# A change to a kernel

A Trainium2 kernel in Tile. Each change is traced through the code before it is run; then its result is given, and at the end why.

## The inputs

The reference program's inputs, by name, type and shape:

~~~text
x: float32 [64, 128, 256]
ctx_1024: float32 [64, 128, 256]
mask_BxS2_ik0: int32 [64, 128]
g_xattn: float32 [1]
g_ffn: float32 [1]
L0_xattn_Wq: float32 [256, 256]
L0_xattn_bq: float32 [256]
L0_xattn_Wk: float32 [256, 256]
L0_xattn_bk: float32 [256]
L0_xattn_Wv: float32 [256, 256]
L0_xattn_bv: float32 [256]
L0_ffn_Wg: float32 [8, 256]
L0_ffn_W1: float32 [8, 512, 256]
L0_ffn_W2: float32 [8, 256, 512]
L0_ffn_W3: float32 [8, 512, 256]
~~~

## The kernel

This version passes the check below. Parts that the changes do not touch are left out, as marked.

~~~python
import math
from contextlib import ExitStack
import concourse.bass as bass
import concourse.tile as tile
from concourse import bass_isa, mybir
from concourse._compat import with_exitstack
from concourse.masks import make_identity
# ... lines 8 to 13 stand in the diff
AX = mybir.AxisListType
PSUM = bass.MemoryType.PSUM
DRAM = bass.MemoryType.DRAM
P = 128
B, S, D = 64, 128, 256
N = B * S
H, DH = 16, 16
E, HID = 8, 512
CAP = N // E
GB = 4
NG = B // GB
GT = GB * S
ROW = D + E
EPS = 1e-5
SCALE = 1.0 / math.sqrt(10.0)
FAR = 16384.0
@with_exitstack
def gated_xattn_moe_kernel(
    ctx: ExitStack,
    tc: tile.TileContext,
    x: bass.AP,
    ctxT: bass.AP,
    mask: bass.AP,
    g_xattn: bass.AP,
    g_ffn: bass.AP,
    wq: bass.AP,
    bq: bass.AP,
    wk: bass.AP,
    bk: bass.AP,
    wv: bass.AP,
    bv: bass.AP,
    wg: bass.AP,
    w1: bass.AP,
    w2: bass.AP,
    w3: bass.AP,
    consts: bass.AP,
    out: bass.AP,
):
    nc = tc.nc
# ... lines 53 to 80 stand in the diff
    nc.vector.memset(ones_bf, 1.0)
    before = cp.tile([P, P], F32, name="before")
    nc.gpsimd.memset(before, 1.0)
    nc.gpsimd.affine_select(
        out=before, in_=before, compare_op=ALU.is_gt, fill=0.0, base=0,
        pattern=[[1, P]], channel_multiplier=-1,
    )
    before_bf = cp.tile([P, P], BF16, name="before_bf")
# ... lines 89 to 96 stand in the diff
        w1_sb = wp.tile([P, 2, HID], F32, name="w1_sb", tag="w1")
        w3_sb = wp.tile([P, 2, HID], F32, name="w3_sb", tag="w3")
        w2_sb = wp.tile([P, HID // P, D], F32, name="w2_sb", tag="w2")
        nc.sync.dma_start(out=w1_sb, in_=w1[e])
        nc.sync.dma_start(out=w3_sb, in_=w3[e])
        nc.sync.dma_start(out=w2_sb, in_=w2[e])
        wts[e] = (w1_sb, w3_sb, w2_sb)
    def split_expert(e):
        pairs = []
        for i, t in enumerate(wts.pop(e)):
            h = wp.tile(list(t.shape), F32R, name=f"wh{i}", tag=f"wh{i}")
            l = wp.tile(list(t.shape), F32R, name=f"wl{i}", tag=f"wl{i}")
            for c in range(2):
                cs = slice(c * t.shape[1] // 2, (c + 1) * t.shape[1] // 2)
                nc.scalar.copy(h[:, cs], t[:, cs])
# ... lines 112 to 306 stand in the diff
    lo = cp.tile([P, E, B], BF16, name="lo")
    hi = cp.tile([P, E, B], BF16, name="hi")
    it8 = cp.tile([P, E], BF16, name="it8")
    it128w = cp.tile([P, P, 16], BF16, name="it128w")
    tile0 = cp.tile([P, B], BF16, name="tile0")
    part = cp.tile([P, 1], F32, name="part")
    with tc.tile_pool(name="sel", bufs=1) as sl, tc.tile_pool(
        name="sel2", bufs=2
    ) as sl2, tc.tile_pool(name="ps_sel", bufs=1, space=PSUM) as ps_sel, tc.tile_pool(
        name="ps_cnt", bufs=2, space=PSUM
    ) as ps_cnt:
        nc.gpsimd.iota(it8, pattern=[[1, E]], base=0, channel_multiplier=0,
                       allow_small_or_imprecise_dtypes=True)
        nc.gpsimd.iota(it128w, pattern=[[1, P], [0, 16]], base=0, channel_multiplier=0,
                       allow_small_or_imprecise_dtypes=True)
        nc.gpsimd.iota(tile0, pattern=[[P, B]], base=0, channel_multiplier=0,
                       allow_small_or_imprecise_dtypes=True)
        nc.gpsimd.iota(part, pattern=[[0, 1]], base=0, channel_multiplier=1,
                       allow_small_or_imprecise_dtypes=True)
        carry = sl.tile([P, E, B], F32, name="carry")
        nc.gpsimd.memset(carry, 1.0)
        nc.gpsimd.memset(carry[:, :, 0:1], 0.0)
        def wide(t):
            return t.unsqueeze(2).to_broadcast([P, E, B])
        top = sl.tile([P, E], F32, name="top")
        nc.vector.tensor_reduce(top, scores, AX.X, ALU.max)
        gtop = sl.tile([P, E], F32, name="gtop")
        nc.gpsimd.partition_all_reduce(gtop, top, P, bass_isa.ReduceOp.max)
        ex = sl.tile([P, E, B], F32, name="ex")
        nc.vector.tensor_tensor(ex, scores, wide(gtop), ALU.subtract)
        nc.scalar.activation(ex, ex, AF.Exp)
        exT = sl.tile([P, B, E], F32, name="exT")
        nc.scalar.copy(exT, ex.rearrange("p e t -> p t e"))
        nc.sync.dma_start(
            out=table[:, D:ROW].rearrange("(t p) e -> p t e", p=P), in_=exT
        )
        def reached(thr):
            cmp = sl2.tile([P, E, B], F32, name="cmp", tag="cmp")
            nc.vector.tensor_tensor(cmp, scores, wide(thr), ALU.is_ge)
            own = sl2.tile([P, E], F32, name="own", tag="own")
            nc.vector.tensor_reduce(own, cmp, AX.X, ALU.add)
            cnt = ps_cnt.tile([P, E], F32, name="cnt", tag="cnt")
            nc.tensor.matmul(cnt, ones, own, start=True, stop=True)
            return cnt
        zero = sl.tile([P, E], F32, name="zero")
        nc.vector.memset(zero, 0.0)
        cnt = reached(zero)
        thr = sl.tile([P, E], I32, name="thr")
        nc.vector.tensor_scalar(thr, cnt, CAP - 0.5, -1.0, ALU.is_lt, ALU.mult)
        for bit in range(30, -1, -1):
            cand = sl2.tile([P, E], I32, name="cand", tag="cand")
            nc.vector.tensor_scalar(cand, thr, 1 << bit, None, ALU.bitwise_xor)
            cnt = reached(cand.bitcast(F32))
            flip = sl2.tile([P, E], I32, name="flip", tag="flip")
            nc.vector.tensor_scalar(
                flip, cnt, CAP - 0.5, float(1 << bit), ALU.is_ge, ALU.mult
# ... lines 363 to 365 left out
        above = sl.tile([P, E, B], BF16, name="above")
        nc.vector.tensor_tensor(above, scores, wide(thr_f), ALU.is_gt)
        on = sl.tile([P, E, B], BF16, name="on")
        nc.vector.tensor_tensor(on, scores, wide(thr_f), ALU.is_equal)
        def ranks(sel, name):
            flat = sel.rearrange("p e t -> p (e t)")
            own = ps_sel.tile([P, E * B], F32, name=f"own_{name}")
            nc.tensor.matmul(own, before_bf, flat, start=True, stop=True)
            tot = ps_sel.tile([P, E * B], F32, name=f"tot_{name}")
            nc.tensor.matmul(tot, ones_bf, flat, start=True, stop=True)
            inc = sl.tile([P, E, B], F32, name=f"inc_{name}")
            incf = inc.rearrange("p e t -> p (e t)")
            nc.vector.tensor_tensor_scan(
                incf, carry.rearrange("p e t -> p (e t)"), tot, 0.0, ALU.mult, ALU.add
            )
            rank = sl.tile([P, E, B], F32, name=f"rank_{name}")
            rankf = rank.rearrange("p e t -> p (e t)")
            nc.vector.tensor_tensor(rankf, incf, tot, ALU.subtract)
            nc.vector.tensor_tensor(rankf, rankf, own, ALU.add)
# ... lines 385 to 388 left out
        nc.vector.tensor_copy(n_above, inc_a[:, :, B - 1])
        nc.vector.tensor_tensor(rank_o, rank_o, wide(n_above), ALU.add)
        def flat(t):
            return t.rearrange("p e t -> p (e t)")
        pos = sl.tile([P, E, B], F32, name="pos")
        nc.vector.scalar_tensor_tensor(
            flat(rank_a), flat(rank_a), FAR, flat(above), ALU.subtract, ALU.mult
        )
        nc.vector.scalar_tensor_tensor(
            flat(rank_o), flat(rank_o), FAR, flat(on), ALU.subtract, ALU.mult
        )
        nc.vector.scalar_tensor_tensor(
            flat(pos), flat(rank_a), FAR, flat(rank_o), ALU.add, ALU.add
        )
        exs = sl.tile([P, E, B], F32, name="exs")
        nc.vector.scalar_tensor_tensor(
            flat(exs), flat(pos), CAP - 0.5, flat(ex), ALU.is_lt, ALU.mult
        )
        zown = sl.tile([P, E], F32, name="zown")
        nc.vector.tensor_reduce(zown, exs, AX.X, ALU.add)
        z = ps_cnt.tile([P, E], F32, name="z", tag="cnt")
        nc.tensor.matmul(z, ones, zown, start=True, stop=True)
        nc.vector.reciprocal(tg_over_z, z)
        nc.vector.tensor_scalar(tg_over_z, tg_over_z, tg[:, 1:2], None, ALU.mult)
        pos_i = sl.tile([P, E, B], I32, name="pos_i")
        nc.vector.tensor_copy(pos_i, pos)
        hi_i = sl.tile([P, E, B], I32, name="hi_i")
        nc.vector.tensor_scalar(hi_i, pos_i, 7, None, ALU.logical_shift_right)
        lo_i = sl.tile([P, E, B], I32, name="lo_i")
# ... lines 418 to 420 left out
    NT = CAP // P
    HT = NT // 2
    NH = HID // P
    HW = HT * P
    with tc.tile_pool(name="idx", bufs=2) as ip, tc.tile_pool(
        name="hot", bufs=2
    ) as op, tc.tile_pool(name="rows", bufs=2 * NT) as rp, tc.tile_pool(
        name="ffn", bufs=2
    ) as fp, tc.tile_pool(name="ybuf", bufs=4) as yp, tc.tile_pool(
        name="ps_idx", bufs=1, space=PSUM
    ) as ps_idx, tc.tile_pool(name="ps_x", bufs=1, space=PSUM) as ps_x, tc.tile_pool(
        name="ps_h", bufs=2, space=PSUM
    ) as ps_h, tc.tile_pool(name="ps_y", bufs=2, space=PSUM) as ps_y:
        def gather(e):
            hot_hi = op.tile([P, B, NT], BF16, name="hot_hi", tag="hot_hi")
            nc.vector.tensor_tensor(
                hot_hi,
                hi[:, e, :].unsqueeze(2).to_broadcast([P, B, NT]),
                it8.unsqueeze(1).to_broadcast([P, B, NT]),
                ALU.is_equal,
            )
            val = op.tile([P, B, 2, NT], BF16, name="val", tag="val")
            nc.vector.tensor_tensor(
                val[:, :, 0, :], hot_hi,
                tile0.unsqueeze(2).to_broadcast([P, B, NT]), ALU.mult,
            )
            nc.vector.tensor_scalar(val[:, :, 1, :], hot_hi, part, None, ALU.mult)
            ps = ps_idx.tile([P, 2 * NT], F32, name="ps_i", tag="idx")
            LB = 16
            for q in range(B // LB):
                hot = op.tile([P, P, LB], BF16, name="hot_lo", tag="hot_lo")
                nc.vector.tensor_tensor(
                    hot,
                    lo[:, e, LB * q : LB * (q + 1)].unsqueeze(1).to_broadcast([P, P, LB]),
                    it128w[:, :, :LB],
                    ALU.is_equal,
                )
                for t in range(LB):
                    b = LB * q + t
                    nc.tensor.matmul(
                        ps, hot[:, :, t], val[:, b].rearrange("p a h -> p (a h)"),
                        start=(b == 0), stop=(b == B - 1),
                    )
            both = ip.tile([P, 2 * NT], F32, name="both", tag="both")
            nc.vector.tensor_copy(both, ps)
            idx = ip.tile([P, NT], I32, name="idx", tag="idx")
            nc.vector.tensor_tensor(idx, both[:, :NT], both[:, NT:], ALU.add)
            rows = []
            for t in range(NT):
                row = rp.tile([P, ROW], F32, name="row", tag="row")
                nc.gpsimd.indirect_dma_start(
                    out=row, out_offset=None, in_=table,
                    in_offset=bass.IndirectOffsetOnAxis(ap=idx[:, t : t + 1], axis=0),
                )
                rows.append(row)
            return idx, rows
        def turn(rows, half):
            mine = rows[half * HT : (half + 1) * HT]
            xh = fp.tile([P, 2, HW], F32R, name="xh", tag="xh")
            xl = fp.tile([P, 2, HW], F32R, name="xl", tag="xl")
            for c in range(2):
                ps = ps_x.tile([P, HW], F32, name="ps_xt", tag="xt")
                for t in range(HT):
                    nc.tensor.transpose(
                        ps[:, t * P : (t + 1) * P], mine[t][:, c * P : (c + 1) * P], ident
                    )
                nc.scalar.copy(xh[:, c, :], ps)
                nc.vector.tensor_tensor(xl[:, c, :], ps, xh[:, c, :].bitcast(F32), ALU.subtract)
            return xh, xl
        def up(w, x2):
# ... lines 491 to 494 left out
            for k in range(NH):
                ks = slice(k * P, (k + 1) * P)
                p1 = ps_h.tile([P, HW], F32, name="p1", tag="p1")
                p3 = ps_h.tile([P, HW], F32, name="p3", tag="p3")
                for ps, wh, wl in ((p1, w1h, w1l), (p3, w3h, w3l)):
                    n = 0
                    for a, b in ((wh, xh), (wl, xh), (wh, xl)):
                        for c in range(2):
                            nc.tensor.matmul(
                                ps, a[:, c, ks], b[:, c, :], start=(n == 0), stop=(n == 5)
# ... lines 505 to 508 left out
                hf = fp.tile([P, HW], F32, name="hf", tag="hf")
                nc.vector.tensor_tensor(hf, act, p3, ALU.mult)
                nc.scalar.copy(hh[:, k, :], hf)
                nc.vector.tensor_tensor(hl[:, k, :], hf, hh[:, k, :].bitcast(F32), ALU.subtract)
            return hh, hl
        def down(e, half, idx, rows, w, h2):
            w2h, w2l = w[2]
            hh, hl = h2
            for t in range(HT):
                n = half * HT + t
                py = ps_y.tile([P, D], F32, name="py", tag="py")
                i = 0
                for a, b in ((hh, w2h), (hl, w2h), (hh, w2l)):
                    for k in range(NH):
                        nc.tensor.matmul(
                            py, a[:, k, t * P : (t + 1) * P], b[:, k, :],
                            start=(i == 0), stop=(i == 3 * NH - 1),
                        )
                        i += 1
                y = yp.tile([P, D], F32, name="y", tag="y")
                nc.vector.tensor_scalar(
                    y, py, rows[n][:, D + e : D + e + 1], tg_over_z[:, e : e + 1],
                    ALU.mult, ALU.mult,
                )
                nc.gpsimd.indirect_dma_start(
                    out=out,
                    out_offset=bass.IndirectOffsetOnAxis(ap=idx[:, n : n + 1], axis=0),
                    in_=y, in_offset=None, compute_op=ALU.add,
                )
        ready = gather(0)
        w = split_expert(0)
        pend = None
        for e in range(E):
            idx, rows = ready
            for half in range(2):
                x2 = turn(rows, half)
                h2 = up(w, x2)
                if half == 0 and e + 1 < E:
                    load_expert(e + 1)
                    ready = gather(e + 1)
                    wn = split_expert(e + 1)
                if pend is not None:
                    down(*pend)
                pend = (e, half, idx, rows, w, h2)
            if e + 1 < E:
# ... lines 554 to 568 stand in the diff
    import concourse.bacc as bacc
    from concourse.bass_utils import run_bass_kernel_spmd
    v = {k: np.asarray(a) for k, a in inputs.items()}
    def halves(a):
        return a.reshape(*a.shape[:-2], a.shape[-2] // P, P, a.shape[-1]).swapaxes(-3, -2)
    ctx = v["ctx_1024"].reshape(NG, GB, S, 2, P).transpose(0, 4, 3, 1, 2).reshape(NG, P, 2, GT)
    given = {
        "x": v["x"].reshape(N, D),
        "ctxT": ctx,
        "mask": v["mask_BxS2_ik0"].reshape(1, N),
# ... lines 579 to 587 stand in the diff
        "w1": halves(v["L0_ffn_W1"].swapaxes(1, 2)),
        "w2": halves(v["L0_ffn_W2"].swapaxes(1, 2)),
        "w3": halves(v["L0_ffn_W3"].swapaxes(1, 2)),
        "consts": _consts(np, ml_dtypes),
    }
    nc = bacc.Bacc("TRN2", target_bir_lowering=False, num_devices=1)
    arrays, args = {}, []
    for name, a in given.items():
        a = np.ascontiguousarray(a)
        arrays[f"in_{name}"] = a
        args.append(
            nc.dram_tensor(
                f"in_{name}", a.shape, mybir.dt.from_np(a.dtype), kind="ExternalInput"
            ).ap()
        )
    args.append(nc.dram_tensor("out_0", (N, D), F32, kind="ExternalOutput").ap())
    with tile.TileContext(nc) as tc:
        gated_xattn_moe_kernel(tc, *args)
    r = run_bass_kernel_spmd(nc, [arrays], core_ids=[0])
    return np.asarray(r.results[0]["out_0"]).reshape(B, S, D)
~~~

## The check

Each version is built for the chip and then run in the instruction-level simulator with its race detector on. The run must end, and the outputs must be finite and agree with the reference within bounds. A version can fail by a data race, a semaphore race, a deadlock, NaN or inf, wrong values, a read of memory that it has not written, or a refusal by the build. The simulator fills memory that was never written with NaN and refuses most reads of bytes that still belong to an earlier tile. Tile gives a tile its slot at its first write; tiles of one tag take their slots in the order in which the code first writes them, while other ready work may be reordered; a deadlock over slots is found when the kernel is built.

## Change 1, to the kernel above

~~~diff
--- before.py
+++ after.py
@@ -8,6 +8,7 @@
 F32 = mybir.dt.float32
 F32R = mybir.dt.float32r
 BF16 = mybir.dt.bfloat16
+F16 = mybir.dt.float16
 I32 = mybir.dt.int32
 AF = mybir.ActivationFunctionType
 ALU = mybir.AluOpType
@@ -53,28 +54,9 @@
     cp = ctx.enter_context(tc.tile_pool(name="const", bufs=1))
     dram = ctx.enter_context(tc.tile_pool(name="dram", bufs=1, space=DRAM))
     table = dram.tile([N, ROW], F32, name="table")
-    cst = cp.tile([P, 3], F32, name="cst")
-    nc.sync.dma_start(out=cst, in_=consts)
-    wq_sb = cp.tile([P, 2, D], F32, name="wq_sb")
-    wk_sb = cp.tile([P, 2, D], F32, name="wk_sb")
-    wv_sb = cp.tile([P, 2, D], F32, name="wv_sb")
-    for t, src in ((wq_sb, wq), (wk_sb, wk), (wv_sb, wv)):
-        nc.scalar.dma_start(out=t, in_=src.rearrange("(c p) d -> p c d", p=P))
-    wg_sb = cp.tile([P, 2, E], F32, name="wg_sb")
-    nc.scalar.dma_start(out=wg_sb, in_=wg)
-    bq_sb = cp.tile([P, 2], F32, name="bq_sb")
-    nc.scalar.dma_start(out=bq_sb, in_=bq)
-    bk_sb = cp.tile([P, 2], F32, name="bk_sb")
-    nc.scalar.dma_start(out=bk_sb, in_=bk)
-    bv_sb = cp.tile([P, D], F32, name="bv_sb")
-    nc.scalar.dma_start(out=bv_sb, in_=bv.to_broadcast([P, D]))
-    gates = cp.tile([P, 2], F32, name="gates")
-    nc.scalar.dma_start(out=gates[:, 0:1], in_=g_xattn.to_broadcast([P, 1]))
-    nc.scalar.dma_start(out=gates[:, 1:2], in_=g_ffn.to_broadcast([P, 1]))
-    tg = cp.tile([P, 2], F32, name="tg")
-    nc.scalar.activation(tg, gates, AF.Tanh)
     ident = cp.tile([P, P], F32, name="ident")
     make_identity(nc, ident)
+    tg = cp.tile([P, 2], F32, name="tg")
     ones = cp.tile([P, P], F32, name="ones")
     nc.vector.memset(ones, 1.0)
     ones_bf = cp.tile([P, P], BF16, name="ones_bf")
@@ -89,8 +71,6 @@
     nc.vector.tensor_copy(before_bf, before)
     neg_half = cp.tile([P, GB], F32, name="neg_half")
     nc.vector.memset(neg_half, -0.5)
-    bqs = cp.tile([P, 2], F32, name="bqs")
-    nc.vector.tensor_scalar(bqs, bq_sb, SCALE, None, ALU.mult)
     scores = cp.tile([P, E, B], F32, name="scores")
     wts = {}
     def load_expert(e):
@@ -112,195 +92,437 @@
                 nc.gpsimd.tensor_tensor(l[:, cs], t[:, cs], h[:, cs].bitcast(F32), ALU.subtract)
             pairs.append((h, l))
         return pairs
-    with tc.tile_pool(name="load", bufs=3) as lp, tc.tile_pool(
-        name="proj", bufs=2
-    ) as pp, tc.tile_pool(name="small", bufs=4) as sp, tc.tile_pool(
-        name="head", bufs=3
-    ) as hp, tc.tile_pool(name="ps_sc", bufs=2, space=PSUM) as ps_sc, tc.tile_pool(
-        name="ps_pt", bufs=2, space=PSUM
-    ) as ps_pt, tc.tile_pool(name="ps_mm", bufs=2, space=PSUM) as ps_mm:
-        def layernorm(dst, src):
+    with ExitStack() as ph1:
+        def pool(name, bufs, **kw):
+            return ph1.enter_context(tc.tile_pool(name=name, bufs=bufs, **kw))
+        c1 = pool("const1", 1)
+        xp = pool("xload", 3)
+        lp = pool("load", 2)
+        ps_mm = pool("ps_mm", 2, space=PSUM)
+        ph0 = ExitStack()
+        st0 = ph0.enter_context(tc.tile_pool(name="stage", bufs=1))
+        cst = c1.tile([P, 4], F32, name="cst")
+        nc.sync.dma_start(out=cst, in_=consts)
+        gates = c1.tile([P, 2], F32, name="gates")
+        nc.sync.dma_start(out=gates[:, 0:1], in_=g_xattn.to_broadcast([P, 1]))
+        nc.sync.dma_start(out=gates[:, 1:2], in_=g_ffn.to_broadcast([P, 1]))
+        x_ld, c_ld = {}, {}
+        def load_group(g):
+            x_g = xp.tile([P, GB, D], F32, name="x_g", tag="x_g")
+            nc.sync.dma_start(
+                out=x_g, in_=x[g * GT : (g + 1) * GT, :].rearrange("(t p) d -> p t d", p=P)
+            )
+            c_g = lp.tile([P, 2, GT], F32, name="c_g", tag="c_g")
+            nc.sync.dma_start(out=c_g, in_=ctxT[g])
+            x_ld[g], c_ld[g] = x_g, c_g
+        load_group(0)
+        raw = {}
+        for nm, src in (("k", wk), ("q", wq), ("v", wv)):
+            t = st0.tile([P, 2, D], F32, name=f"w{nm}_raw")
+            nc.sync.dma_start(out=t, in_=src.rearrange("(c p) d -> p c d", p=P))
+            raw[nm] = t
+        braw = st0.tile([3, 3, D], F32, name="braw")
+        for i, src in enumerate((bq, bk, bv)):
+            nc.sync.dma_start(out=braw[:, i, :], in_=src.to_broadcast([3, D]))
+        mi = st0.tile([B, S], I32, name="mi")
+        nc.sync.dma_start(out=mi, in_=mask.rearrange("o (b s) -> (o b) s", s=S))
+        mr = st0.tile([3 * NG, GT], I32, name="mr")
+        for i in range(3):
+            nc.sync.dma_start(
+                out=mr[i * NG : (i + 1) * NG], in_=mask.rearrange("o (g k) -> (o g) k", k=GT)
+            )
+        wg_sb = c1.tile([P, 2, E], F32, name="wg_sb")
+        nc.sync.dma_start(out=wg_sb, in_=wg)
+        nc.scalar.activation(tg, gates, AF.Tanh)
+        neg_id = c1.tile([P, P], BF16, name="neg_id")
+        nc.vector.tensor_scalar(neg_id, ident, -1.0, None, ALU.mult)
+        id_bf = c1.tile([P, P], BF16, name="id_bf")
+        nc.vector.tensor_copy(id_bf, ident)
+        ones_w = c1.tile([3, GT], BF16, name="ones_w")
+        nc.vector.memset(ones_w, 1.0)
+        wq_s = c1.tile([P, 2, D], F32, name="wq_s")
+        nc.vector.tensor_scalar(
+            wq_s.rearrange("p c (d h) -> p c d h", h=H),
+            raw["q"].rearrange("p c (h d) -> p c d h", h=H), SCALE, None, ALU.mult,
+        )
+        wk_f = st0.tile([P, 2, D], F32, name="wk_f")
+        nc.vector.tensor_copy(
+            wk_f.rearrange("p c (d h) -> p c d h", h=H),
+            raw["k"].rearrange("p c (h d) -> p c d h", h=H),
+        )
+        wv_f = st0.tile([P, 2, D], F32, name="wv_f")
+        nc.vector.tensor_scalar(wv_f, raw["v"], tg[:, 0:1], None, ALU.mult)
+        def two(t, nm):
+            h = c1.tile([P, 2, D], F32R, name=f"{nm}_h")
+            l = c1.tile([P, 2, D], F32R, name=f"{nm}_l")
+            nc.vector.tensor_copy(h, t)
+            nc.vector.tensor_tensor(l, t, h.bitcast(F32), ALU.subtract)
+            return h, l
+        wk_2 = two(wk_f, "wk")
+        wv_2 = two(wv_f, "wv")
+        bf = st0.tile([3, 3, D], F32, name="bf")
+        for i in range(2):
+            src = braw[:, i, :].rearrange("p (h d) -> p d h", h=H)
+            dst = bf[:, i, :].rearrange("p (d h) -> p d h", h=H)
+            nc.vector.tensor_scalar(dst, src, SCALE if i == 0 else 1.0, None, ALU.mult)
+        nc.vector.tensor_scalar(bf[:, 2, :], braw[:, 2, :], tg[0:3, 0:1], None, ALU.mult)
+        b_parts = c1.tile([3, 3, D], BF16, name="b_parts")
+        bp = [st0.tile([3, 3, D], BF16, name=f"bp{i}") for i in range(3)]
+        rest = st0.tile([3, 3, D], F32, name="rest")
+        nc.vector.tensor_copy(bp[0], bf)
+        nc.vector.tensor_tensor(rest, bf, bp[0], ALU.subtract)
+        nc.vector.tensor_copy(bp[1], rest)
+        nc.vector.tensor_tensor(bp[2], rest, bp[1], ALU.subtract)
+        nc.vector.tensor_scalar(b_parts, bp[0], cst[0:3, 1:2], None, ALU.mult)
+        for i in (1, 2):
+            pick = st0.tile([3, 3, D], BF16, name=f"pick{i}")
+            nc.vector.tensor_scalar(pick, bp[i], cst[0:3, 1 + i : 2 + i], None, ALU.mult)
+            nc.vector.tensor_tensor(b_parts, b_parts, pick, ALU.add)
+        mf = st0.tile([B, S], F32, name="mf")
+        nc.vector.tensor_scalar(mf, mi, 0.0, None, ALU.not_equal)
+        some = st0.tile([B, 1], F32, name="some")
+        nc.vector.tensor_reduce(some, mf, AX.X, ALU.max)
+        some_w = st0.tile([B, P], F32, name="some_w")
+        nc.vector.tensor_copy(some_w, some.to_broadcast([B, P]))
+        live_ps = ps_mm.tile([P, GT], F32, name="live_ps", tag="mm")
+        nc.tensor.matmul(live_ps[:, :B], some_w, ident[:B, :B], start=True, stop=True)
+        live = c1.tile([P, B], F32, name="live")
+        nc.vector.tensor_copy(live, live_ps[:, :B])
+        live_bf = c1.tile([3, B], BF16, name="live_bf")
+        nc.vector.tensor_copy(live_bf, live[0:3, :])
+        mb = st0.tile([3 * NG, GT], BF16, name="mb")
+        nc.vector.tensor_scalar(mb, mr, 0.0, cst[: 3 * NG, 0:1], ALU.is_equal, ALU.mult)
+        mb_d = dram.tile([3, N], BF16, name="mb_d")
+        nc.sync.dma_start(out=mb_d.rearrange("t (g k) -> (t g) k", k=GT), in_=mb)
+        ph0.close()
+        kp = pool("stack", 4)
+        qp1 = pool("parts", 1)
+        ap1 = pool("projA", 1)
+        vp = pool("vals", 3)
+        pp = pool("post", 2)
+        sp = pool("small", 4)
+        hp = pool("head", 3)
+        ps_s = pool("ps_s", 2, space=PSUM)
+        ps_t = pool("ps_t", 2, space=PSUM)
+        ps_o = pool("ps_o", 2, space=PSUM)
+        HT2 = 2 * P
+        NR, MR, XR = 96, 99, 102
+        for i in range(4):
+            for nm in ("qst", "kst"):
+                t = kp.tile([P, H, HT2], BF16, name=nm, tag=nm)
+                nc.gpsimd.memset(t[NR:], 1.0)
+        def layernorm(dst, src, keep=None):
             st = sp.tile([P, GB, 6], F32, name="st", tag="st")
             mv = sp.tile([P, GB, 2], F32, name="mv", tag="mv")
             for j in range(GB):
                 nc.vector.bn_stats(st[:, j, :], src[:, j, :])
                 nc.vector.bn_aggr(mv[:, j, :], st[:, j, :])
+            nm = sp.tile([P, GB], F32, name="nm", tag="nm")
+            nc.gpsimd.tensor_scalar(nm, mv[:, :, 0], -1.0, None, ALU.mult)
             ve = sp.tile([P, GB], F32, name="ve", tag="ve")
-            nc.vector.tensor_scalar(ve, mv[:, :, 1], EPS, None, ALU.add)
+            nc.gpsimd.tensor_scalar(ve, mv[:, :, 1], EPS, None, ALU.add)
             rstd = sp.tile([P, GB], F32, name="rstd", tag="rstd")
             nc.gpsimd.tensor_tensor(rstd, ve, neg_half, ALU.pow)
+            if keep is not None:
+                nc.gpsimd.tensor_tensor(rstd, rstd, keep, ALU.mult)
             for j in range(GB):
-                nc.vector.tensor_scalar(
-                    dst[:, j, :], src[:, j, :], mv[:, j, 0:1], rstd[:, j : j + 1],
-                    ALU.subtract, ALU.mult,
-                )
-        def transpose_rows(dst, src):
-            for c in range(2):
-                ps = ps_mm.tile([P, GT], F32, name="ps_t", tag="mm")
-                for j in range(GB):
-                    nc.tensor.transpose(
-                        ps[:, j * P : (j + 1) * P], src[:, j, c * P : (c + 1) * P], ident
-                    )
-                if c == 0:
-                    nc.scalar.copy(dst[:, c, :], ps)
-                else:
-                    nc.vector.tensor_copy(dst[:, c, :], ps)
-        def load_group(g):
-            x_g = lp.tile([P, GB, D], F32, name="x_g", tag="x_g")
-            nc.sync.dma_start(
-                out=x_g, in_=x[g * GT : (g + 1) * GT, :].rearrange("(t p) d -> p t d", p=P)
-            )
-            c_g = lp.tile([P, 2, GT], F32, name="c_g", tag="c_g")
-            nc.sync.dma_start(out=c_g, in_=ctxT[g])
-            m_g = lp.tile([P, GT], I32, name="m_g", tag="m_g")
-            nc.sync.dma_start(
-                out=m_g, in_=mask[:, g * GT : (g + 1) * GT].to_broadcast([P, GT])
-            )
-            return x_g, c_g, m_g
-        def project(x_g, c_g, m_g):
-            keep = pp.tile([P, 2, GT], F32, name="keep", tag="keep")
-            for par in range(2):
-                nc.vector.tensor_scalar(
-                    keep[:, par, :], m_g, 0.0, cst[:, par : par + 1], ALU.not_equal, ALU.mult
-                )
-            mb = pp.tile([P, GT], BF16, name="mb", tag="mb")
-            nc.vector.tensor_scalar(mb, m_g, 0.0, cst[:, 2:3], ALU.is_equal, ALU.mult)
-            xn = pp.tile([P, GB, D], F32, name="xn", tag="xn")
-            layernorm(xn, x_g)
-            xnT = pp.tile([P, 2, GT], F32, name="xnT", tag="xnT")
-            transpose_rows(xnT, xn)
-            qT = pp.tile([P, 2, GT], F32, name="qT", tag="qT")
-            kT = pp.tile([P, 2, 2, GT], F32, name="kT", tag="kT")
-            for c in range(2):
-                pk = ps_mm.tile([P, GT], F32, name="pk", tag="mm")
+                nc.gpsimd.tensor_scalar(
+                    dst[:, j, :], src[:, j, :], nm[:, j : j + 1], rstd[:, j : j + 1],
+                    ALU.add, ALU.mult,
+                )
+        def transpose_rows(dst, src, c):
+            ps = ps_mm.tile([P, GT], F32, name="ps_tr", tag="mm")
+            for j in range(GB):
+                nc.tensor.transpose(
+                    ps[:, j * P : (j + 1) * P], src[:, j, c * P : (c + 1) * P], ident
+                )
+            nc.scalar.copy(dst[:, c, :], ps)
+        def three(ps, outs):
+            for t in range(3):
+                nc.scalar.copy(outs[t], ps)
+                if t < 2:
+                    nc.tensor.matmul(
+                        ps, neg_id, outs[t], start=False, stop=True, skip_group_check=True
+                    )
+        vals, halves_q, halves_k, x1s = {}, {}, {}, {}
+        def stage_a(g):
+            box = {}
+            def norm():
+                if g + 1 < NG:
+                    load_group(g + 1)
+                xn = ap1.tile([P, GB, D], F32, name="xn", tag="xn")
+                layernorm(xn, x_ld[g], live[:, g * GB : (g + 1) * GB])
+                box["xn"] = xn
+                ch = ap1.tile([P, 2, GT], F32R, name="ch", tag="ch")
+                cl = ap1.tile([P, 2, GT], F32R, name="cl", tag="cl")
+                c_g = c_ld.pop(g)
+                for c in range(2):
+                    nc.vector.tensor_copy(ch[:, c], c_g[:, c])
+                    nc.gpsimd.tensor_tensor(
+                        cl[:, c], c_g[:, c], ch[:, c].bitcast(F32), ALU.subtract
+                    )
+                box["c"] = ch, cl
+                box["xnT"] = ap1.tile([P, 2, GT], F32, name="xnT", tag="xnT")
+                box["q"] = qp1.tile([P, 3, 2, GT], BF16, name="q_parts", tag="q_parts")
+                box["k"] = qp1.tile([P, 3, 2, GT], BF16, name="k_parts", tag="k_parts")
+                box["qd"] = dram.tile([3, DH, H, GT], BF16, name=f"qd{g}")
+                box["kd"] = dram.tile([3, DH, H, GT], BF16, name=f"kd{g}")
+                va = vp.tile([P, GB, H, 50], BF16, name="va", tag="va")
+                nc.gpsimd.memset(va[:, :, :, 48:49], 1.0)
+                vals[g] = va
+            def turn(c):
+                transpose_rows(box["xnT"], box["xn"], c)
+            def query(c):
+                ps = ps_mm.tile([P, GT], F32, name="pq", tag="mm")
+                cs = slice(c * P, (c + 1) * P)
+                nc.tensor.matmul(
+                    ps, b_parts[:, 0, cs],
+                    live_bf[:, g * GB : (g + 1) * GB].unsqueeze(2).to_broadcast([3, GB, P]),
+                    start=True, stop=False,
+                )
                 for cc in range(2):
                     nc.tensor.matmul(
-                        pk, wk_sb[:, cc, c * P : (c + 1) * P], c_g[:, cc, :],
-                        start=(cc == 0), stop=(cc == 1),
-                    )
-                for par in range(2):
-                    nc.vector.scalar_tensor_tensor(
-                        kT[:, c, par, :], pk, bk_sb[:, c : c + 1], keep[:, par, :],
-                        ALU.add, ALU.mult,
-                    )
-            for c in range(2):
-                pq = ps_mm.tile([P, GT], F32, name="pq", tag="mm")
-                for cc in range(2):
+                        ps, wq_s[:, cc, cs], box["xnT"][:, cc, :], start=False, stop=(cc == 1)
+                    )
+                three(ps, [box["q"][:, t, c, :] for t in range(3)])
+            def key(c):
+                ps = ps_mm.tile([P, GT], F32, name="pk", tag="mm")
+                cs = slice(c * P, (c + 1) * P)
+                ch, cl = box["c"]
+                nc.tensor.matmul(ps, b_parts[:, 1, cs], ones_w, start=True, stop=False)
+                n = 0
+                for w, a in ((wk_2[0], ch), (wk_2[1], ch), (wk_2[0], cl)):
+                    for cc in range(2):
+                        nc.tensor.matmul(
+                            ps, w[:, cc, cs], a[:, cc, :], start=False, stop=(n == 5)
+                        )
+                        n += 1
+                three(ps, [box["k"][:, t, c, :] for t in range(3)])
+            def value(jj):
+                ps = ps_mm.tile([P, 2, D], F32, name="pv", tag="mm")
+                ch, cl = box["c"]
+                for i in range(2):
+                    tok = slice((2 * jj + i) * P, (2 * jj + i + 1) * P)
                     nc.tensor.matmul(
-                        pq, wq_sb[:, cc, c * P : (c + 1) * P], xnT[:, cc, :],
-                        start=(cc == 0), stop=(cc == 1),
-                    )
-                nc.scalar.activation(
-                    qT[:, c, :], pq, AF.Identity, bias=bqs[:, c : c + 1], scale=SCALE
-                )
-            return qT, kT, mb
-        def attend(j, x_g, c_g, qT, kT, mb, x1_g):
-            tok = slice(j * P, (j + 1) * P)
-            pv_ps = ps_mm.tile([P, GT], F32, name="pv", tag="mm")
-            for cc in range(2):
-                nc.tensor.matmul(
-                    pv_ps[:, :D], c_g[:, cc, tok], wv_sb[:, cc, :],
-                    start=(cc == 0), stop=(cc == 1),
-                )
-            va = hp.tile([P, H, DH + 1], F32, name="va", tag="va")
-            nc.gpsimd.memset(va[:, :, DH : DH + 1], 1.0)
-            nc.vector.tensor_tensor(
-                va[:, :, :DH],
-                pv_ps[:, :D].rearrange("p (h d) -> p h d", d=DH),
-                bv_sb.rearrange("p (h d) -> p h d", d=DH),
-                ALU.add,
+                        ps[:, i], ones_w[:, :P], b_parts[:, 2, :], start=True, stop=False
+                    )
+                    n = 0
+                    for a, w in ((ch, wv_2[0]), (cl, wv_2[0]), (ch, wv_2[1])):
+                        for cc in range(2):
+                            nc.tensor.matmul(
+                                ps[:, i], a[:, cc, tok], w[:, cc, :], start=False, stop=(n == 5)
+                            )
+                            n += 1
+                va = vals[g]
+                v4 = ps.rearrange("p j (h d) -> p j h d", d=DH)
+                for t in range(3):
+                    out_t = va[:, 2 * jj : 2 * jj + 2, :, t * DH : (t + 1) * DH]
+                    nc.scalar.copy(out_t, v4)
+                    if t < 2:
+                        for i in range(2):
+                            nc.tensor.matmul(
+                                v4[:, i], neg_id, out_t[:, i], start=False, stop=True,
+                                skip_group_check=True,
+                            )
+            def put(nm):
+                for t in range(3):
+                    nc.sync.dma_start(
+                        out=box[nm + "d"][t].rearrange("(c d) h k -> (d h) c k", c=2),
+                        in_=box[nm][:, t],
+                    )
+            return [
+                norm, lambda: key(0), lambda: key(1), lambda: put("k"),
+                lambda: turn(0), lambda: turn(1), lambda: query(0), lambda: query(1),
+                lambda: put("q"), lambda: value(0), lambda: value(1),
+            ], box
+        def stacks(hf, box):
+            g = hf // 2
+            tok = slice((hf % 2) * HT2, (hf % 2 + 1) * HT2)
+            q = kp.tile([P, H, HT2], BF16, name="qst", tag="qst")
+            k = kp.tile([P, H, HT2], BF16, name="kst", tag="kst")
+            r = 0
+            for n in (3, 2, 1):
+                nc.sync.dma_start(
+                    out=k[r : r + DH * n], in_=box["kd"][0:n, :, :, tok],
+                )
+                nc.sync.dma_start(
+                    out=q[r : r + DH * n],
+                    in_=box["qd"][3 - n, :, :, tok].unsqueeze(0).to_broadcast([n, DH, H, HT2]),
+                )
+                r += DH * n
+            nc.sync.dma_start(
+                out=k[NR:MR],
+                in_=mb_d[:, hf * HT2 : (hf + 1) * HT2].unsqueeze(1).to_broadcast([3, H, HT2]),
             )
-            po = None
-            for pair in range(2):
-                sc = ps_sc.tile([P, 2, 4, P], F32, name="sc", tag="sc")
-                for ii in range(2):
-                    i = 2 * pair + ii
-                    r = slice(32 * i, 32 * i + 32)
+            halves_q[hf], halves_k[hf] = q, k
+        mx_of = {}
+        def stage_s(b):
+            hf, i2 = b // 2, b % 2
+            tok = slice(i2 * P, (i2 + 1) * P)
+            def bank(i):
+                if i2 == 0 and i == 0:
+                    mx_of[hf] = sp.tile([P, 2, H], F32, name="mx", tag="mx")
+                q, k = halves_q[hf], halves_k[hf]
+                sc = ps_s.tile([P, 4, P], F32, name="sc", tag="sc")
+                for m in range(4):
+                    h = 4 * i + m
                     nc.tensor.matmul(
-                        sc[:, ii],
-                        ones_bf[r, :],
-                        mb[r, tok].unsqueeze(1).to_broadcast([32, 4, P]),
-                        start=True, stop=False,
-                    )
-                for c in range(2):
-                    for ii in range(2):
-                        i = 2 * pair + ii
-                        r = slice(32 * i, 32 * i + 32)
+                        sc[:, m, :], q[:MR, h, tok], k[:MR, h, tok], start=True, stop=True
+                    )
+                nc.vector.tensor_reduce(
+                    mx_of[hf][:, i2, 4 * i : 4 * i + 4], sc, AX.X, ALU.max
+                )
+            def finish():
+                mx = mx_of.pop(hf)
+                nm = sp.tile([P, 2, 3, H], BF16, name="nmx", tag="nmx")
+                neg = sp.tile([P, 2, H], F32, name="neg", tag="neg")
+                nc.gpsimd.tensor_scalar(neg, mx, -1.0, None, ALU.mult)
+                nc.gpsimd.tensor_scalar(nm[:, :, 0, :], mx, -1.0, None, ALU.mult)
+                nc.gpsimd.tensor_tensor(neg, neg, nm[:, :, 0, :], ALU.subtract)
+                nc.gpsimd.tensor_scalar(nm[:, :, 1, :], neg, 1.0, None, ALU.mult)
+                nc.gpsimd.tensor_tensor(nm[:, :, 2, :], neg, nm[:, :, 1, :], ALU.subtract)
+                mt = ps_mm.tile([3 * H, 2, P], BF16, name="mt", tag="mm")
+                for i in range(2):
+                    nc.tensor.transpose(
+                        mt[:, i, :], nm[:, i].rearrange("p t h -> p (t h)"), id_bf
+                    )
+                ms = sp.tile([3 * H, 2, P], BF16, name="ms", tag="ms")
+                nc.scalar.copy(ms, mt)
+                nc.sync.dma_start(out=halves_q[hf][MR:XR], in_=ms)
+            ps = [lambda i=i: bank(i) for i in range(4)]
+            if i2 == 1:
+                ps.append(finish)
+            return ps
+        def stage_p(b):
+            g, j = b // GB, b % GB
+            hf, i2 = b // 2, b % 2
+            tok = slice(i2 * P, (i2 + 1) * P)
+            box = {}
+            def score(i):
+                if i == 0 and j == 0:
+                    x1s[g] = pp.tile([P, GB, D], F32, name="x1_g", tag="x1_g")
+                q, k = halves_q[hf], halves_k[hf]
+                st = ps_t.tile([P, 4, P], F32, name="sct", tag="sct")
+                for m in range(4):
+                    h = 4 * i + m
+                    nc.tensor.matmul(
+                        st[:, m, :], k[:XR, h, tok], q[:XR, h, tok], start=True, stop=True
+                    )
+                pf = hp.tile([P, 4, P], F32, name="pf", tag="pf")
+                nc.scalar.activation(pf, st, AF.Exp)
+                phi = hp.tile([P, 4, P], F16, name="phi", tag="phi")
+                nc.scalar.activation(phi, st, AF.Exp)
+                plo = hp.tile([P, 4, P], F16, name="plo", tag="plo")
+                eng = nc.gpsimd if i % 2 else nc.vector
+                eng.tensor_tensor(plo, pf, phi, ALU.subtract)
+                box[i] = phi, plo
+            def weigh(i):
+                if i % 2 == 0:
+                    box["po"] = ps_o.tile([P, 8, 50], F32, name="po", tag="po")
+                if i == 0:
+                    box["at"] = hp.tile([P, H, DH], F32, name="at", tag="at")
+                po = box["po"]
+                phi, plo = box.pop(i)
+                for m in range(4):
+                    h = 4 * i + m
+                    o = po[:, h % 8, 0:49]
+                    v = vals[g][:, j, h, 0:49]
+                    nc.tensor.matmul(o, phi[:, m, :], v, start=True, stop=False)
+                    nc.tensor.matmul(o, plo[:, m, :], v, start=False, stop=True)
+                if i % 2 == 1:
+                    hs = slice(4 * i - 4, 4 * i + 4)
+                    rden = sp.tile([P, 8], F32, name="rden", tag="rden")
+                    nc.vector.reciprocal(rden, po[:, :, 48])
+                    rs = sp.tile([P, 8, DH], F32, name="rs", tag="rs")
+                    nc.vector.tensor_reduce(
+                        rs, po[:, :, 0:48].rearrange("p h (t d) -> p h d t", t=3), AX.X, ALU.add
+                    )
+                    nc.vector.tensor_tensor(
+                        box["at"][:, hs, :], rs,
+                        rden.unsqueeze(2).to_broadcast([P, 8, DH]), ALU.mult,
+                    )
+                if i == 3:
+                    nc.gpsimd.tensor_tensor(
+                        x1s[g][:, j, :], box["at"].rearrange("p h d -> p (h d)"),
+                        x_ld[g][:, j, :], ALU.add,
+                    )
+            return score, weigh
+        def stage_r(g):
+            box = {}
+            def norm():
+                x_ld.pop(g)
+                x1_g = x1s.pop(g)
+                rows = slice(g * GT, (g + 1) * GT)
+                nc.sync.dma_start(
+                    out=out[rows, :].rearrange("(t p) d -> p t d", p=P), in_=x1_g
+                )
+                xn2 = pp.tile([P, GB, D], F32, name="xn2", tag="xn2")
+                layernorm(xn2, x1_g)
+                nc.sync.dma_start(
+                    out=table[rows, 0:D].rearrange("(t p) d -> p t d", p=P), in_=xn2
+                )
+                box["xn2"] = xn2
+                box["xn2T"] = pp.tile([P, 2, GT], F32, name="xn2T", tag="xn2T")
+            def route():
+                xn2T = box["xn2T"]
+                ps = ps_mm.tile([P, GT], F32, name="ps_rt", tag="mm")
+                for j in range(GB):
+                    for cc in range(2):
                         nc.tensor.matmul(
-                            sc[:, ii, 2 * c : 2 * c + 2, :], qT[r, c, tok], kT[r, c, :, tok],
-                            start=False, stop=(c == 1),
+                            ps[:, j * E : (j + 1) * E],
+                            xn2T[:, cc, j * P : (j + 1) * P], wg_sb[:, cc, :],
+                            start=(cc == 0), stop=(cc == 1),
                         )
-                scf = sc.rearrange("p i m k -> p (i m) k")
-                top = sp.tile([P, 8], F32, name="top", tag="top")
-                nc.vector.tensor_reduce(top, scf, AX.X, ALU.max)
-                pr = hp.tile([P, 8, P], F32, name="pr", tag="pr")
-                nc.vector.tensor_tensor(
-                    pr, scf, top.unsqueeze(2).to_broadcast([P, 8, P]), ALU.subtract
-                )
-                nc.scalar.activation(pr, pr, AF.Exp)
-                if po is None:
-                    po = ps_mm.tile([P, GT], F32, name="po", tag="mm")
-                for ii in range(2):
-                    i = 2 * pair + ii
-                    pt = ps_pt.tile([P, 4, P], F32, name="pt", tag="pt")
-                    for m in range(4):
-                        nc.tensor.transpose(pt[:, m, :], pr[:, 4 * ii + m, :], ident)
-                    ptS = hp.tile([P, 4, P], F32, name="ptS", tag="ptS")
-                    nc.scalar.copy(ptS, pt)
-                    for m in range(4):
-                        h = 8 * (m // 2) + 2 * i + m % 2
-                        nc.tensor.matmul(
-                            po[:, h * (DH + 1) : (h + 1) * (DH + 1)],
-                            ptS[:, m, :], va[:, h, :],
-                            start=True, stop=True,
-                        )
-            pov = po[:, : H * (DH + 1)].rearrange("p (h d) -> p h d", d=DH + 1)
-            rden = sp.tile([P, H], F32, name="rden", tag="rden")
-            nc.vector.reciprocal(rden, pov[:, :, DH])
-            nc.vector.tensor_scalar(rden, rden, tg[:, 0:1], None, ALU.mult)
-            x1v = x1_g[:, j, :].rearrange("p (h d) -> p h d", d=DH)
-            nc.vector.tensor_tensor(
-                x1v, pov[:, :, :DH], rden.unsqueeze(2).to_broadcast([P, H, DH]), ALU.mult
-            )
-            nc.vector.tensor_tensor(x1_g[:, j, :], x1_g[:, j, :], x_g[:, j, :], ALU.add)
-        def route(g, x1_g):
-            rows = slice(g * GT, (g + 1) * GT)
-            nc.sync.dma_start(
-                out=out[rows, :].rearrange("(t p) d -> p t d", p=P), in_=x1_g
-            )
-            xn2 = pp.tile([P, GB, D], F32, name="xn2", tag="xn2")
-            layernorm(xn2, x1_g)
-            nc.sync.dma_start(
-                out=table[rows, 0:D].rearrange("(t p) d -> p t d", p=P), in_=xn2
-            )
-            xn2T = pp.tile([P, 2, GT], F32, name="xn2T", tag="xn2T")
-            transpose_rows(xn2T, xn2)
-            ps = ps_mm.tile([P, GT], F32, name="ps_s", tag="mm")
-            for j in range(GB):
-                for cc in range(2):
-                    nc.tensor.matmul(
-                        ps[:, j * E : (j + 1) * E],
-                        xn2T[:, cc, j * P : (j + 1) * P], wg_sb[:, cc, :],
-                        start=(cc == 0), stop=(cc == 1),
-                    )
-            nc.vector.tensor_copy(
-                scores[:, :, g * GB : (g + 1) * GB],
-                ps[:, : GB * E].rearrange("p (t e) -> p e t", e=E),
-            )
-        loaded = {0: load_group(0)}
-        pending = None
-        for g in range(NG):
-            if g + 1 < NG:
-                loaded[g + 1] = load_group(g + 1)
-            x_g, c_g, m_g = loaded.pop(g)
-            qT, kT, mb = project(x_g, c_g, m_g)
-            x1_g = lp.tile([P, GB, D], F32, name="x1_g", tag="x1_g")
-            for j in range(GB):
-                attend(j, x_g, c_g, qT, kT, mb, x1_g)
-                if j == 0 and pending is not None:
-                    route(*pending)
-            pending = (g, x1_g)
-        route(*pending)
+                nc.vector.tensor_copy(
+                    scores[:, :, g * GB : (g + 1) * GB],
+                    ps[:, : GB * E].rearrange("p (t e) -> p e t", e=E),
+                )
+            return [
+                norm, lambda: transpose_rows(box["xn2T"], box["xn2"], 0),
+                lambda: transpose_rows(box["xn2T"], box["xn2"], 1), route,
+            ]
+        AHEAD_A, AHEAD_S = 9, 3
+        a_queue, box_of = [], {}
+        late = None
+        r_queue = []
+        for b in range(-AHEAD_A, B + 6):
+            ab = b + AHEAD_A
+            if ab % GB == 0 and ab // GB < NG:
+                pieces, bx = stage_a(ab // GB)
+                box_of[ab // GB] = bx
+                a_queue += pieces
+            todo = []
+            sb = b + AHEAD_S
+            need = b + AHEAD_S + 2
+            pre = []
+            if need % 2 == 0 and 0 <= need < B:
+                pre.append(lambda hf=need // 2: stacks(hf, box_of[hf // 2]))
+            s_pieces = stage_s(sb) if 0 <= sb < B else []
+            p_now = stage_p(b) if 0 <= b < B else None
+            if b >= GB and b % GB == 0 and b // GB - 1 < NG:
+                r_queue += stage_r(b // GB - 1)
+            na = -(-len(a_queue) // (GB - ab % GB))
+            a_now, a_queue = a_queue[:na], a_queue[na:]
+            r_now, r_queue = r_queue[:1], r_queue[1:]
+            fill = a_now + r_now
+            for f in pre:
+                f()
+            for i in range(4):
+                if p_now:
+                    p_now[0](i)
+                if s_pieces:
+                    s_pieces.pop(0)()
+                if late is not None:
+                    late()
+                    late = None
+                n = -(-len(fill) // (4 - i))
+                for f in fill[:n]:
+                    f()
+                fill = fill[n:]
+                if p_now:
+                    late = lambda w=p_now[1], i=i: w(i)
+            for f in s_pieces:
+                f()
     wp = ctx.enter_context(tc.tile_pool(name="ffn_w", bufs=2))
     load_expert(0)
     tg_over_z = cp.tile([P, E], F32, name="tg_over_z")
@@ -554,15 +776,14 @@
                 w = wn
         down(*pend)
 def _consts(np, ml_dtypes):
-    p = np.arange(P)
-    even = (p // DH) % 2 == 0
     a = np.float32(-1e9).astype(ml_dtypes.bfloat16).astype(np.float32)
     b = np.float32(-1e9 - float(a)).astype(ml_dtypes.bfloat16).astype(np.float32)
     c = np.float32(-1e9 - float(a) - float(b))
     assert float(c) == float(c.astype(ml_dtypes.bfloat16))
-    parts = np.zeros(32, np.float32)
-    parts[:3] = a, b, c
-    return np.stack([even, ~even, np.tile(parts, 4)], axis=1).astype(np.float32)
+    out = np.zeros((P, 4), np.float32)
+    out[: 3 * NG, 0] = np.repeat([a, b, c], NG)
+    out[:3, 1:4] = np.eye(3)
+    return out
 def kernel(**inputs):
     import ml_dtypes
     import numpy as np
@@ -579,9 +800,9 @@
         "g_xattn": v["g_xattn"].reshape(1, 1),
         "g_ffn": v["g_ffn"].reshape(1, 1),
         "wq": v["L0_xattn_Wq"],
-        "bq": v["L0_xattn_bq"].reshape(2, P).T,
+        "bq": v["L0_xattn_bq"].reshape(1, D),
         "wk": v["L0_xattn_Wk"],
-        "bk": v["L0_xattn_bk"].reshape(2, P).T,
+        "bk": v["L0_xattn_bk"].reshape(1, D),
         "wv": v["L0_xattn_Wv"],
         "bv": v["L0_xattn_bv"].reshape(1, D),
         "wg": halves(v["L0_ffn_Wg"].T),
~~~

### Trace

1. Hunks in order.
 - F16 alias added.
 - Constant loads (cst, weights, biases, gates) leave pool `const`; `tg` is now declared early and `bqs` is dropped.
 - Phase 1 is rewritten. It adds pools const1, xload(3), load(2), stage(1, closed early), stack(4), parts, projA, vals(3), post(2), small(4) and head(3), and PSUM pools ps_mm, ps_s, ps_t, ps_o with 2 buffers each. It also adds DRAM tiles `mb_d`, `qd{g}`, `kd{g}` and a new piece scheduler.
 - `_consts` becomes [P,4].
 - bq and bk become [1,D].

2. PSUM space. `mm` holds at most [P,512] F32, one bank. `sc` and `sct` are [P,4,128] F32, one bank each. `po` is 8·50·4 = 1600 bytes, one bank. Four tags of two buffers make 8 banks of 8. No `po` head crosses a bank. This closes.

3. SBUF space, bytes per partition.
 - stack: 2 tags · 4 · 16·256·2 = 65536. xload 3·4096 = 12288. load 8192.
 - const1: wq_s 2048, four `two` tiles 8192, b_parts 1536, ones_w 1024, identities 512, small items about 470, near 13784.
 - parts 2·6144 = 12288. projA 4·4096 = 16384. vals 3·6400 = 19200. post 2·3·4096 = 24576. head 3·5120 = 15360. small about 6900.
 - const: about 4120 before phase 1, plus at most 6324 for later tiles.
 - Sum near 204964. The Trainium skill's SBUF page gives about 208 KiB usable, 212992. The margin is near 8 KB. It fits. Pool stage is closed before stack opens, and ffn_w opens after `ph1`.

4. Constants and mask. `out[: 3 * NG, 0]` fills 48 rows with a, b, c, matching `mr` [48,512] and `cst[: 3 * NG, 0:1]`. `np.eye(3)` lands in columns 1..3, read as `cst[0:3, 1:2]` and `cst[0:3, 1 + i : 2 + i]`. The names agree, and `mb_d` is written before its first read. This closes.

5. `three`: the group ends, `nc.scalar.copy(outs[t], ps)` reads it, then a `neg_id` matmul with `start=False` adds −part. For `key` and `query` one group covers the whole 512 columns, so the bits are set and the add is real. The read and the following write share a tile, so Tile orders them. This closes.

6. `value(jj)` puts two groups in one bank: `ps[:, i]` is 256 columns, i=0 at bytes 0..1023 and i=1 at 1024..2047. Does the second `start=True` disturb the first? The i=0 group runs to its stop, then i=1 issues `ps[:, i], ones_w[:, :P], b_parts[:, 2, :], start=True`. The skill's PSUM page says such a matmul clears the written bits of the whole 2 KiB bank on the quadrants written, leaving data alone. Columns 0..255 keep V but with clear bits. `out_t` for t=0 then takes hi, and `nc.tensor.matmul(v4[:, i], neg_id, out_t[:, i], start=False` for i=0 overwrites: ps = −hi. Part 1 becomes −hi; the next matmul adds +hi (bits now set), leaving 0. The sum is hi − hi + 0 = 0. For j = 0 and 2 of every group, attention values vanish. Columns 256..511 are correct. This is a wrong-value fault whenever tanh(g_xattn) is non-zero, but it raises nothing during the run.

7. Stacks. Setup: `for i in range(4): for nm in ("qst", "kst"): t = kp.tile(...)` then `nc.gpsimd.memset(t[NR:], 1.0)`. Eight tiles are created, filling all four slots of each tag; partitions 96..127 of each are 1.0. Those handles are then dropped.

8. `stacks(hf, box)` calls `kp.tile` again for `qst` and `kst`. These are the fifth and later tiles of each tag, in slots taken from the memset tiles. Writes to q: loop n = 3, 2, 1 with r = 0, 48, 80 covers rows 0..95. `finish` writes `halves_q[hf][MR:XR]`, rows 99..101. Rows 96..98 of q have no write. Writes to k: rows 0..95, then `k[NR:MR]`, rows 96..98. Rows 99..101 of k have no write.

9. Are the unwritten rows read? `stage_s` multiplies `q[:MR, h, tok], k[:MR, h, tok]`, MR = 99, so q rows 96..98 are read, meant as the ones that meet the mask rows. `stage_p` uses `k[:XR, h, tok]`, XR = 102, so k rows 99..101 are read, meant as ones that meet −max. Both rely on 1.0 left by a different tile in the same slot. Could a write under the new name supply them? Every `halves_q` and `halves_k` writer was listed in step 8; none does. The check refuses most reads of bytes that still belong to an earlier tile.

10. First occurrence by hand. The loop starts at b = −9. `need = b + 5` reaches 0 at b = −5, so `stacks(0, ...)` runs; by then group 0's puts were issued (11 pieces over 4 trips: 3, 3, 3, 2; put("q") is the ninth, in the trip b = −7). At b = −3, sb = 0 and `bank(0)` issues the matmul on `q[:99]`. That read contains rows 96..98 of the fifth `qst` tile. It happens on every schedule, since no instruction writes them. The middle trip hf = 16 and the last, hf = 31, behave the same.

11. DMA shapes. `k[r : r + DH * n]` is [48,16,256] against a [3,16,16,256] source, and `halves_q[hf][MR:XR]` [3,16,256] takes `ms` [48,2,128]. The counts agree: 196608 and 12288. The partition side steps one row in dim 0 on each side. Element order also agrees, with ms partition t·16+h flattening to (t, h, tok). Whether the builder accepts unequal ranks is not shown by the printed lines.

12. Engines and dtypes. GpSimd operands in `layernorm`, `finish`, `weigh` and `plo` are all SBUF. `nc.vector.tensor_reduce(rs, po...)` has one PSUM input. `mt` is BF16, matching the transpose input `nm`. `phi` F16 against `va` BF16 is a mix with no fp32 operand; the Trainium skill does not say it is forbidden. Memset of `t[NR:]` starts at partition 96, a quadrant boundary. No fault is proven here.

13. Slot liveness. `load_group(g+1)` writes a third x slot while g and g−1 may be held; `x_ld` of g−1 ends at its last `weigh`. vals has 3 slots and post has 2, against a lead of 9 tiles, a little over two groups. At b = 4g−9 stage g begins while groups g−3 to g−1 may be live: `va` of g−3 is last read at b = 4(g−3)+3 = 4g−9, its `late` at 4g−8. The new write waits for readers that depend on nothing from it. No cycle is found.

14. Weighing. Two faults are established. Step 6 spoils values silently and would show only at the comparison. Steps 8 to 10 give a read of bytes that the new tile never wrote, still owned by the memset tiles, on the first score matmul of tile 0. The simulator stops there, before any output is compared. A refusal over DMA shapes is possible but unproven. The forecast is a failure by the stale read of q rows 96..98.

Verdict before the run: it reads memory that it has not written, or goes out of bounds (chance of passing: 4 in 100).

### Result

The version read memory that it had not written, or went out of bounds.

~~~text
RuntimeError: Attempt to read data for sbuf tensor qst_370 (id: 71) accessed memory that's potentially conflicting with
  - qst_209 (line 212, id: 49)
~~~

## Trying a fix

Steps 7 to 10 found it: `qst_370` is read in rows 96..98, whose bytes still belong to `qst_209`, the memset tile of line 212. The repair keeps those handles for `q` and, likewise, `k`. Step 6's cleared bits in `value` are mended too.

~~~diff
--- before.py
+++ after.py
@@ -196,5 +196,5 @@
         nc.sync.dma_start(out=mb_d.rearrange("t (g k) -> (t g) k", k=GT), in_=mb)
         ph0.close()
-        kp = pool("stack", 4)
+        kp = pool("stack", 1)
         qp1 = pool("parts", 1)
         ap1 = pool("projA", 1)
@@ -208,8 +208,10 @@
         HT2 = 2 * P
         NR, MR, XR = 96, 99, 102
+        ring = {}
         for i in range(4):
             for nm in ("qst", "kst"):
-                t = kp.tile([P, H, HT2], BF16, name=nm, tag=nm)
+                t = kp.tile([P, H, HT2], BF16, name=f"{nm}{i}", tag=f"{nm}{i}")
                 nc.gpsimd.memset(t[NR:], 1.0)
+                ring[nm, i] = t
         def layernorm(dst, src, keep=None):
             st = sp.tile([P, GB, 6], F32, name="st", tag="st")
@@ -302,14 +304,17 @@
                 ps = ps_mm.tile([P, 2, D], F32, name="pv", tag="mm")
                 ch, cl = box["c"]
+                nc.tensor.matmul(
+                    ps, ones_w[:, :P],
+                    b_parts[:, 2, :].unsqueeze(1).to_broadcast([3, 2, D]),
+                    start=True, stop=False,
+                )
                 for i in range(2):
                     tok = slice((2 * jj + i) * P, (2 * jj + i + 1) * P)
-                    nc.tensor.matmul(
-                        ps[:, i], ones_w[:, :P], b_parts[:, 2, :], start=True, stop=False
-                    )
                     n = 0
                     for a, w in ((ch, wv_2[0]), (cl, wv_2[0]), (ch, wv_2[1])):
                         for cc in range(2):
                             nc.tensor.matmul(
-                                ps[:, i], a[:, cc, tok], w[:, cc, :], start=False, stop=(n == 5)
+                                ps[:, i], a[:, cc, tok], w[:, cc, :], start=False,
+                                stop=(i == 1 and n == 5),
                             )
                             n += 1
@@ -339,6 +344,6 @@
             g = hf // 2
             tok = slice((hf % 2) * HT2, (hf % 2 + 1) * HT2)
-            q = kp.tile([P, H, HT2], BF16, name="qst", tag="qst")
-            k = kp.tile([P, H, HT2], BF16, name="kst", tag="kst")
+            q = ring["qst", hf % 4]
+            k = ring["kst", hf % 4]
             r = 0
             for n in (3, 2, 1):
~~~

Eight lasting tiles of 8192 bytes keep the pool at 65536 bytes. Rows 96..98 of `q` and 99..101 of `k` keep their ones, and Tile orders each refill after the old reads. One 512-column bias matmul now opens both halves in `value`, so later subtractions accumulate. The remaining risks are the group check on the shared bank, the float16 and bfloat16 mix, and values that the first stop hid. Chance of passing: 72 in 100.

The patched version passed the check.

The pass confirms that the patched version builds, meets no refused read and agrees within bounds; it was not run on a chip. The patch cures the ownership fault, since the ones now belong to the tiles that are read. Both rings keep four tiles and the change's lead over the tiles, so no part of it is given up. The `value` hunk was not tested alone, so the run does not prove it.

## Why change 1 failed

The deciding rule is the check's: most reads of bytes that still belong to an earlier tile are refused, and this matmul's read of `q` rows 96..98 is among them. Before the change no rows were preset for later tiles: `mb` was written whole for each group before its matmul read it.

By the code, a chip would probably read 1.0 anyway: if the four memset tiles of each tag take its four slots, every slot receives the ones, and no later tile of the tag writes those rows. If each slot did receive them, only the checker objects to this fault, and the ring changes who owns the ones, not the values read (not run).

The rule for `value` is the PSUM page's: `start=True` clears the written bits of the whole bank on the quadrants written, and a later matmul without it overwrites there. The old kernel's `pv_ps` held a single group in its bank.

The trace in hindsight. The forecast was right. Steps 7 to 10 decided it, naming rows, reader and first trip.

Step 13 is false: "a third x slot while g and g−1 may be held". At b = 4g−9, g−2 is also still to be read by `weigh`: its tiles are b = 4g−8 to 4g−5, so all three slots are held and the load of g+1 must wait for g−2. The patched version's pass closes the cycle doubt.

Step 3 stands: its "about 6900" is 6720 by raw sizes and 6912 if each tile is padded to 32 bytes per partition. The sum 204964 takes the 6912 beside raw sizes elsewhere, and with 6720 it is 204772; either count fits.

Step 11's doubt about ranks is settled: the build went through. Step 12's mix of float16 and bfloat16 also passed.

Step 6's second fault follows from the PSUM page. The stopped read masked it, and no run shows it alone. The patched version lacks it: one `start=True` matmul covers all of `ps`.

To carry over. A new tile inherits nothing from an earlier tile in its slot, so check that each tile has every byte its readers take written under its own handle. Constant rows can be written again in each new tile, or set once in tiles that are allocated once and reused by handle.
